# A change to a kernel

A Trainium2 kernel in raw Bass for eight cores. Each change is traced through the code before it is run; then its result is given, and at the end why.

## The inputs

From the reference program:

~~~python
kernel_name = 'mk_hybrid_d2_jaxref_1024_d737d4'
~~~

The reference program's inputs, by name, type and shape, before any split over the cores:

~~~text
L0_attn_a_x: float32 [8, 2048, 1024]
L0_attn_a_W_qkv: float32 [3072, 1024]
L0_attn_a_W_out: float32 [1024, 1024]
L0_attn_a_b_out: float32 [1024]
L0_attn_b_W_q: float32 [1024, 1024]
L0_attn_b_W_k: float32 [1024, 1024]
L0_attn_b_W_v: float32 [1024, 1024]
L0_attn_b_W_o: float32 [1024, 1024]
L0_attn_b_k_lod1: float32 [64, 2048]
L0_attn_b_v_lod1: float32 [64, 2048]
L0_attn_b_k_lod2: float32 [64, 2048]
L0_attn_b_v_lod2: float32 [64, 2048]
L0_ffn_w12: float32 [8, 2048, 1024]
L0_ffn_w3: float32 [8, 1024, 1024]
L0_ffn_shared_w1: float32 [4096, 1024]
L0_ffn_shared_w2: float32 [4096, 1024]
L0_ffn_shared_w3: float32 [1024, 4096]
L0_ffn_router_w: float32 [8, 1024]
L0_ffn_expert_bias: float32 [8]
L1_attn_a_W_DQ: float32 [1024, 32]
L1_attn_a_b_DQ: float32 [32]
L1_attn_a_W_UQ: float32 [32, 1024]
L1_attn_a_b_UQ: float32 [1024]
L1_attn_a_W_DKV: float32 [1024, 32]
L1_attn_a_b_DKV: float32 [32]
L1_attn_a_W_UK: float32 [32, 1024]
L1_attn_a_b_UK: float32 [1024]
L1_attn_a_W_UV: float32 [32, 1024]
L1_attn_a_b_UV: float32 [1024]
L1_attn_a_W_QR: float32 [32, 256]
L1_attn_a_b_QR: float32 [256]
L1_attn_a_W_KR: float32 [1024, 32]
L1_attn_a_b_KR: float32 [32]
L1_attn_a_W_O: float32 [1024, 1024]
L1_attn_a_b_O: float32 [1024]
L1_attn_b_Wq_w: float32 [1024, 1024]
L1_attn_b_Wq_b: float32 [1024]
L1_attn_b_Wk_w: float32 [1024, 1024]
L1_attn_b_Wk_b: float32 [1024]
L1_attn_b_Wv_w: float32 [1024, 1024]
L1_attn_b_Wv_b: float32 [1024]
L1_attn_b_Wo_w: float32 [1024, 1024]
L1_attn_b_Wo_b: float32 [1024]
L1_ffn_ln_gamma: float32 [1024]
L1_ffn_ln_beta: float32 [1024]
L1_ffn_mu: float32 [1024, 16, 16]
L1_ffn_scale: float32 [1]
L1_ffn_w1: float32 [16, 1024, 256]
L1_ffn_b1: float32 [16, 256]
L1_ffn_w2: float32 [16, 256, 1024]
L1_ffn_b2: float32 [16, 1024]
~~~

## The kernel

This version passes the check below. Parts that the changes do not touch are left out, as marked.

~~~python
import numpy as np
import ml_dtypes
from contextlib import ExitStack
import concourse.bass as bass
import concourse.mybir as mybir
from concourse.bass_utils import run_bass_kernel_spmd
F32 = mybir.dt.float32
BF16 = mybir.dt.bfloat16
AF = mybir.ActivationFunctionType
ALU = mybir.AluOpType
AX = mybir.AxisListType
BF = ml_dtypes.bfloat16
# ... lines 13 to 15 left out
DC = D // 128
# ... lines 17 to 22 left out
def prep_weights(I):
# ... lines 24 to 93 left out
    W["ones_col_bf"] = np.ones((128, 1), dtype=BF)
    W["ones_row"] = np.ones((1, 2048), np.float32)
    W["ones_row_bf"] = np.ones((1, 128), dtype=BF)
# ... lines 97 to 115 left out
    r = np.arange(128)[:, None]
    u = np.arange(4480)[None, :]
    dqk = u - BAND_OFF - r
    W["mask_band"] = ((dqk >= 0) & (dqk <= 511)).astype(BF)
    u2 = np.arange(4992)[None, :]
# ... lines 121 to 126 stand in the diff
    "ac_soft": "s_sq s_msq s_rl s_rn s_ml s_mr s_de s_ce s_gelu",
    "pe_sparse": "b_qk b_pi b_vm b_k1m b_s1 b_trm b_s b_av b_rp b_out b_mm",
    "ve_sparse": "b_one b_cos b_sin b_rot b_v b_k1 b_top b_sel b_selT b_mask b_rc b_cp b_o b_x b_mx b_m b_p b_b",
    "ac_sparse": "b_exp b_sq b_ln b_rt",
    "pe_latent": "l_cm l_qm l_vm l_s l_av l_out l_mm",
# ... lines 132 to 135 left out
class Prog:
    def __init__(self, nc, es, known):
        self.nc, self.es, self.known = nc, es, known
        self.sems, self.count, self.table = {}, {}, {}
        self.stage = None
# ... lines 141 to 146 left out
    def tick(self, signal, *key):
        name, s = self.sem(signal)
        step = 16 if signal.startswith("dma") else 1
        self.count[name] += step
        self.also(signal, *key)
        self.also(signal, "last")
        return s, step
    def also(self, signal, *key):
        self.table[(self.stage, signal) + key] = self.count[self.sem(signal)[0]]
    def seen(self, signal, *key):
        return self.sem(signal)[1], (self.known[(self.stage, signal) + key] if self.known else 1)
ENDS = {"pe": "end_pe", "ve": "end_ve", "ac": "end_ac", "po": "end_po", "sp": "end_sp"}
# ... lines 159 to 163 left out
class Mem:
    def __init__(self, P, W, io):
        nc = self.nc = P.nc
        self.hbm = {}
        for name, arr in W.items():
            dt = BF16 if arr.dtype == BF else F32
            self.hbm[name] = nc.dram_tensor(name, list(arr.shape), dt, kind="ExternalInput").ap()
        for name, shape, kind in io:
            self.hbm[name] = nc.dram_tensor(name, shape, F32, kind=kind).ap()
        self.n = 0
        self.xT = [self.sb(P.es, f"S_xT{i}", [128, N], F32) for i in range(DC)]
        self.yT = [self.sb(P.es, f"S_yT{i}", [128, N], BF16) for i in range(DC)]
        self.ident = self.sb(P.es, "S_ident", [128, 128], BF16)
        self.ones = self.sb(P.es, "S_ones", [128, 128], BF16)
        self.ones_row = self.sb(P.es, "S_ones_row", [1, 512], F32)
        self.tri = self.sb(P.es, "S_tri", [128, 128], BF16)
        self.eps = self.sb(P.es, "S_eps", [128, 1], F32)
    def sb(self, es, name, shape, dt):
        self.n += 1
        return es.enter_context(self.nc.sbuf_tensor(f"{name}_{self.n}", shape, dt))
    def ps(self, es, name, shape, dt):
        self.n += 1
        return es.enter_context(self.nc.psum_tensor(f"{name}_{self.n}", shape, dt))
class Stage:
    def __init__(self, P, M, es):
        self.P, self.M, self.es = P, M, es
    def sb(self, name, shape, dt, es=None):
        return self.M.sb(es or self.es, name, shape, dt)
    def ps(self, name, shape, dt, es=None):
        return self.M.ps(es or self.es, name, shape, dt)
    def pe(self, e):
        pass
    def ve(self, e):
        pass
    def ac(self, e):
        pass
    def po(self, e):
        pass
# ... lines 202 to 205 left out
def cols(nb):
    return slice(512 * nb, 512 * (nb + 1))
class Consts(Stage):
    def sp(self, e):
        P, M = self.P, self.M
        for i in range(DC):
            e.dma_start(out=M.xT[i][:], in_=M.hbm["xin"][128 * i:128 * (i + 1), :]
# ... lines 213 to 219 left out
    def ve(self, e):
        e.memset(self.M.eps[:], 1e-5)
        e.memset(self.M.ones[:], 1.0)
class Store(Stage):
    def sp(self, e):
        P, M = self.P, self.M
        for i in range(DC):
            e.dma_start(out=M.hbm["xout"][128 * i:128 * (i + 1), :], in_=M.xT[i][:]
# ... lines 228 to 233 stand in the diff
        self.half = src is S.M.yT
        self.xb = [S.sb(f"nxb{i}", [128, 512], BF16, es) for i in range(4)]
        self.sq = [S.sb(f"nsq{i}", [128, 512], BF16, es) for i in range(4)]
        self.xm = [S.sb(f"nxm{i}", [128, 512], F32, es) for i in range(3)]
        self.mean = S.sb("nmean", [128, 512], F32, es)
        self.msq = S.sb("nmsq", [128, 512], F32, es)
        self.rs = S.sb("nrs", [128, 512], F32, es)
    def key(self, *k):
        return (self.tag,) + k
    def pe(self, e, nb):
# ... lines 244 to 259 stand in the diff
        if not self.half:
# ... lines 261 to 340 stand in the diff
        self.cfg, self.causal = cfg, cfg["causal"]
        self.vt = self.sb("avt", [128, NT, 1024], BF16)
        self.kt = [self.sb(f"akt{i}", [128, N], BF16) for i in range(2)]
        self.wqk = [[self.sb(f"awqk{i}{j}", [128, DC, 128], BF16) for j in range(2)]
                    for i in range(2)]
# ... lines 346 to 349 left out
        self.nb_t = self.sb("anbt", [128, 8], F32)
        self.nbias = [self.sb(f"anb{i}", [128, 1], F32) for i in range(2)]
        self.qa = [self.sb(f"aqa{i}", [128, N], BF16) for i in range(4)]
        self.psum = self.ps("aps", [128, 8 * 512], F32)
# ... lines 354 to 360 stand in the diff
        self.s_sb = self.sb("assb", [128, 512], F32)
        self.qa += [self.sb(f"aqb{i}", [128, N], BF16) for i in range(4)]
        self.steps = []
        for pr in range(8):
# ... lines 365 to 373 left out
        for nb in range(4):
# ... lines 375 to 381 left out
    def fill(self, pr):
# ... lines 383 to 390 left out
        yield ("bias", pr + 1)
# ... lines 392 to 428 left out
                f[piece] = len(f)
        return f
    def qk_dst(self, pr, j, nb):
        return (self.qa[pr] if j == 0 else self.kt[pr % 2])[:, cols(nb)]
    def pe(self, e):
        P, M, cfg = self.P, self.M, self.cfg
        head = list(self.head())
        for nb in range(5):
            if nb < 4:
                self.norm.pe(e, nb)
            for hb, g, what in head:
                if hb != nb - 1:
                    continue
# ... lines 442 to 448 stand in the diff
                    for i in range(DC):
                        ins = e.matmul(b, M.yT[i][:, 128 * nt:128 * (nt + 1)],
                                       self.wvo[:, i, 512 * h:512 * h + 512],
                                       start=(i == 0), stop=(i == DC - 1))
                    ins.then_inc(*P.tick("a_hmm", g))
                else:
                    j = what[2]
                    e.wait_ge(*P.seen(f"dma_w{'qk'[j]}0", 0))
                    for i in range(DC):
                        ins = e.matmul(b, self.wqk[0][j][:, i, :], M.yT[i][:, cols(hb)],
# ... lines 459 to 465 left out
        for what, *k in self.order():
            if what == "score":
                self.pe_score(e, *k)
            elif what == "av":
                self.pe_av(e, *k)
            elif what == "qk":
# ... lines 472 to 477 left out
                ins = e.matmul(self.bank[6 + f % 2], self.wqk[pr % 2][j][:, i, :],
                               M.yT[i][:, cols(nb)], start=(i == 0), stop=(i == DC - 1))
# ... lines 480 to 483 left out
            elif what == "bound":
                self.pe_bound(e, *k, fills)
            elif what == "out":
# ... lines 487 to 496 left out
    def pe_bound(self, e, pr, j, nb, fills):
        P = self.P
# ... lines 499 to 501 left out
        e.matmul(self.bank[6 + f % 2], self.M.ones[:], self.nb_sq[:], start=True, stop=True
                 )._wait_ge(*P.seen("a_nsq", pr, j, nb)).then_inc(*P.tick("a_fmm", f))
    def pe_score(self, e, t):
        P = self.P
# ... lines 506 to 521 left out
    def pe_av(self, e, t):
        P = self.P
# ... lines 524 to 536 left out
        for h in range(2):
            ins = e.matmul(self.bank[5][64 * h:64 * h + 64, q0:512], self.M.ones[:, 0:64],
                           pb[:, h, q0:512], start=first, stop=last)
        ins.then_inc(*P.tick("a_av", t))
    def ve(self, e):
        P, M, cfg = self.P, self.M, self.cfg
# ... lines 543 to 545 left out
        for nb in range(5):
            if nb < 4:
                self.norm.ve(e, nb)
            for hb, g, what in head:
                if hb != nb - 1:
                    continue
                b = self.bank[g % 4]
                if what[0] == "v":
                    nt, h = what[1:]
# ... lines 555 to 558 left out
                    else:
                        if g == 0:
                            e.wait_ge(*P.seen("dma_bv", "last"))
                        e.tensor_tensor(dst, b, self.bv[:, 512 * h:512 * h + 512], ALU.add
                                        )._wait_ge(*P.seen("a_hmm", g)).then_inc(*P.tick("a_hev", g))
                else:
                    j = what[2]
                    self.ve_qk(e, 0, j, hb, b)._wait_ge(*P.seen("a_hmm", g)
                                                        ).then_inc(*P.tick("a_hev", g))
                    P.also("a_hev", "qk", j, hb)
# ... lines 569 to 576 stand in the diff
        self.ve_bias(e, 0)
        for what, *k in self.order():
            if what == "score":
                t = k[0]
                pr, qb, kt, first, last = self.steps[t]
# ... lines 582 to 587 left out
            elif what == "av":
# ... lines 589 to 598 left out
            elif what == "qk" and k[3] == DC - 1:
# ... lines 600 to 606 left out
            elif what == "bound":
                self.ve_bound(e, *k, fills)
            elif what == "bias":
                self.ve_bias(e, k[0])
            elif what == "out" and k[2] == DC - 1:
# ... lines 612 to 615 left out
                e.scalar_tensor_tensor(M.xT[oc][:, cols(qb)], self.bank[6 + f % 2],
                                       self.bcols[:, 16 + oc:17 + oc], M.xT[oc][:, cols(qb)],
                                       ALU.add, ALU.add)._wait_ge(*P.seen("a_fmm", f)
# ... lines 619 to 621 left out
    def ve_qk(self, e, pr, j, nb, b):
        s = self.cfg["scale"] if j == 0 else 1.0
        if self.cfg.get("bq_col"):
            return e.tensor_scalar(self.qk_dst(pr, j, nb), b,
                                   self.bcols[:, 8 * j + pr:8 * j + pr + 1], s, ALU.add, ALU.mult)
        return e.tensor_scalar_mul(self.qk_dst(pr, j, nb), b, s)
    def ve_bound(self, e, pr, j, nb, fills):
        P = self.P
# ... lines 630 to 639 left out
    def ve_bias(self, e, pr):
        P, t = self.P, self.nb_t
# ... lines 642 to 646 left out
        if pr >= 2:
            e.wait_ge(*P.seen("a_exp", (pr - 1) * self.per_pair - 1))
        e.tensor_scalar(self.nbias[pr % 2][:], t[:, 4:5], -1.0, -2.0, ALU.mult, ALU.add
                        )._wait_ge(*P.seen("a_root", pr)).then_inc(*P.tick("a_nb", pr))
    def ac(self, e):
# ... lines 652 to 659 stand in the diff
                self.ac_bias(e, k[0])
            elif what == "score":
                t = k[0]
                pr, qb, kt, first, last = self.steps[t]
                q0 = self.lo(qb, kt)
# ... lines 665 to 670 left out
                e.activation(self.pt[t % 3][:, :, q0:512], sc[:, :, q0:512], AF.Exp,
                             bias=self.nbias[pr % 2][:, 0:1])._wait_ge(*P.seen("a_s", t)
                                                                       ).then_inc(*P.tick("a_exp", t))
    def ac_bias(self, e, pr):
        P, t = self.P, self.nb_t
        e.activation(t[:, 3:4], t[:, 2:3], AF.Ln)._wait_ge(*P.seen("a_mm", pr)
                                                           ).then_inc(*P.tick("a_ln", pr))
        e.activation(t[:, 4:5], t[:, 3:4], AF.Exp, scale=0.5)._wait_ge(*P.seen("a_ln", pr)
                                                                       ).then_inc(*P.tick("a_root", pr))
    def po(self, e):
        P, M, cfg = self.P, self.M, self.cfg
        for h in range(2):
            c0 = cfg["voff"] + 512 * h
            e.dma_start(out=self.wvo[:, :, 512 * h:512 * h + 512],
                        in_=wide(M.hbm[cfg["wv"]])[:, :, c0:c0 + 512]).then_inc(*P.tick(f"dma_wv{h}"))
        self.load_qk(e, 0)
        self.load_qk(e, 1)
        for nb in range(4):
# ... lines 689 to 695 stand in the diff
        e.wait_ge(*P.seen("a_hmm", 39))
        for h in range(2):
            e.dma_start(out=self.wvo[:, 4 * h:4 * h + 4, :],
                        in_=wide(M.hbm[cfg["wo"]])[:, 4 * h:4 * h + 4, :]).then_inc(*P.tick("dma_wo"))
        for pr in range(2, 8):
# ... lines 701 to 703 left out
        P, M, cfg = self.P, self.M, self.cfg
# ... lines 705 to 711 left out
        P, M, cfg = self.P, self.M, self.cfg
# ... lines 713 to 719 left out
class Experts(Stage):
    def __init__(self, P, M, es):
        super().__init__(P, M, es)
# ... lines 723 to 736 left out
        p = self.ps("mps", [128, 8 * 512], F32)
# ... lines 738 to 743 left out
        P, M = self.P, self.M
# ... lines 745 to 748 left out
        P, M = self.P, self.M
# ... lines 750 to 754 left out
    def po(self, e):
        P, M = self.P, self.M
# ... lines 757 to 780 left out
    def pe(self, e):
        P, M = self.P, self.M
        e.wait_ge(*P.seen("dma_mr", "last"))
        e.wait_ge(*P.seen("dma_mc", "last"))
        for nt in range(NT):
            if nt > 0:
                e.wait_ge(*P.seen("m_sig", nt - 1))
            for i in range(DC):
                ins = e.matmul(self.prt, M.yT[i][:, 128 * nt:128 * (nt + 1)], self.router[:, i, :],
# ... lines 790 to 795 left out
        for ex in range(12):
# ... lines 797 to 803 left out
            for cc in range(8):
# ... lines 805 to 807 left out
                for nb in range(4):
# ... lines 809 to 812 left out
                    for i in range(DC):
                        ins = e.matmul(b[0], w[:, i, 0:128], M.yT[i][:, cols(nb)],
# ... lines 815 to 818 left out
                    for i in range(DC):
                        ins = e.matmul(b[1], w[:, i, 128:256], M.yT[i][:, cols(nb)],
# ... lines 821 to 832 left out
    def ac(self, e):
        P = self.P
        for nt in range(NT):
            if nt > 0:
                e.wait_ge(*P.seen("m_gate", nt - 1))
            e.activation(self.sc1[:], self.prt, AF.Sigmoid)._wait_ge(*P.seen("m_rt", nt)
                                                                     ).then_inc(*P.tick("m_sig", nt))
        for j in range(384):
            if j >= 2:
                e.wait_ge(*P.seen("m_u", j - 2))
            e.activation(self.silu[j % 2][:], self.pa[j % 2][0], AF.Silu)._wait_ge(
                *P.seen("m_h1", j)).then_inc(*P.tick("m_silu", j))
    def ve(self, e):
        P, M = self.P, self.M
# ... lines 847 to 861 left out
        for ex in range(12):
# ... lines 863 to 878 left out
            for q in range(32):
                dcb, nb = q // 4, q % 4
                x = M.xT[dcb][:, cols(nb)]
# ... lines 882 to 885 left out
class Bound:
    def __init__(self, S, banks, tag):
        self.S, self.P, self.M, self.banks, self.tag = S, S.P, S.M, banks, tag
        self.sq = [S.sb(f"bnsq{i}", [128, 512], BF16) for i in range(2)]
        self.mx = S.sb("bnmx", [128, 8], F32)
        self.t = S.sb("bnt", [128, 8], F32)
        self.out = S.sb("bnout", [128, 2], F32)
# ... lines 893 to 899 left out
    def pe(self, e, g, pair):
        P, tag = self.P, self.tag
        for n, j, nb, tl, first, last in self.tiles(pair):
            rows = tl.shape[0]
            grp = 4 * j + nb
            if first and grp >= 2:
                e.wait_ge(*P.seen(tag + "_mx", g, grp - 2))
            e.matmul(self.banks[grp % 2], self.M.ones[0:rows, :], self.sq[n % 2][0:rows, :],
                     start=first, stop=last)._wait_ge(*P.seen(tag + "_sq", g, n)
                                                      ).then_inc(*P.tick(tag + "_mm", g, n))
    def ac(self, e, g, pair):
        P, tag = self.P, self.tag
        for n, j, nb, tl, first, last in self.tiles(pair):
            rows = tl.shape[0]
            if n >= 2:
                e.wait_ge(*P.seen(tag + "_mm", g, n - 2))
            e.activation(self.sq[n % 2][0:rows, :], tl[:, cols(nb)], AF.Square
                         ).then_inc(*P.tick(tag + "_sq", g, n))
        t = self.t
        e.activation(t[:, 3:4], t[:, 2:3], AF.Ln)._wait_ge(*P.seen(tag + "_p", g)
                                                           ).then_inc(*P.tick(tag + "_ln", g))
        e.activation(t[:, 4:5], t[:, 3:4], AF.Exp, scale=0.5)._wait_ge(
            *P.seen(tag + "_ln", g)).then_inc(*P.tick(tag + "_rt", g))
    def ve(self, e, g, pair):
        P, tag, t = self.P, self.tag, self.t
        for n, j, nb, tl, first, last in self.tiles(pair):
            if last:
                grp = 4 * j + nb
                e.tensor_reduce(self.mx[:, grp:grp + 1], self.banks[grp % 2], AX.X, ALU.max
                                )._wait_ge(*P.seen(tag + "_mm", g, n)).then_inc(*P.tick(tag + "_mx", g, grp))
        e.tensor_reduce(t[:, 0:1], self.mx[:, 0:4], AX.X, ALU.max)._wait_ge(
            *P.seen(tag + "_mx", g, 7))
        e.tensor_reduce(t[:, 1:2], self.mx[:, 4:8], AX.X, ALU.max).then_inc(*P.tick(tag + "_m", g))
        e.tensor_mul(t[:, 2:3], t[:, 0:1], t[:, 1:2])._wait_ge(*P.seen(tag + "_m", g)
                                                               ).then_inc(*P.tick(tag + "_p", g))
        e.tensor_scalar(self.out[:, 0:1], t[:, 4:5], -1.0, -2.0, ALU.mult, ALU.add)._wait_ge(
            *P.seen(tag + "_rt", g)).then_inc(*P.tick(tag + "_b", g, "q"))
        e.tensor_scalar(self.out[:, 1:2], self.out[:, 0:1], -NBIG, None, ALU.add)._wait_ge(
            *P.seen(tag + "_b", g, "q")).then_inc(*P.tick(tag + "_b", g))
class SparseAttention(Stage):
    def __init__(self, P, M, es):
        super().__init__(P, M, es)
# ... lines 942 to 960 left out
        p = self.ps("bps", [128, 8 * 512], F32)
# ... lines 962 to 975 left out
        P, M = self.P, self.M
# ... lines 977 to 981 left out
    def po(self, e):
        P, M = self.P, self.M
        e.dma_start(out=self.kl[:], in_=M.hbm["l0b_klod1gT2"]).then_inc(*P.tick("dma_bkl"))
        for g in range(4):
            e.dma_start(out=self.cos[:, 0:N], in_=M.hbm["rope_cos2"]).then_inc(*P.tick("dma_cs", g))
            e.dma_start(out=self.sin[:], in_=M.hbm["rope_sin2"]).then_inc(*P.tick("dma_cs", g))
            for n, k in enumerate("qkv"):
                e.dma_start(out=self.w[n][:], in_=wide(M.hbm[f"l0b_w{k}T"])[:, :, 256 * g:256 * g + 256]
                            ).then_inc(*P.tick(f"dma_bw{k}", g))
            e.dma_start(out=self.wo[:], in_=wide(M.hbm["l0b_woT"])[:, 2 * g:2 * g + 2, :]
                        ).then_inc(*P.tick("dma_bwo", g))
            meet(P, e, "po", (g, "a"))
            e.dma_start(out=self.cos[:], in_=M.hbm["mask_band"][:, 1536:3712]).then_inc(*P.tick("dma_bm", g))
            e.dma_start(out=self.sin[:], in_=M.hbm["mask_step"][:, 1920:3968]).then_inc(*P.tick("dma_bm", g))
            for tag in "bc":
                meet(P, e, "po", (g, tag))
# ... lines 998 to 1002 left out
    def pe(self, e):
        P, M = self.P, self.M
        e.wait_ge(*P.seen("dma_bcst", "last"))
        e.wait_ge(*P.seen("dma_bkl", "last"))
        for g in range(4):
            for n, j, oc, nb in self.qk_blocks():
# ... lines 1009 to 1011 left out
                for i in range(DC):
                    ins = e.matmul(self.bank[n % 2], self.w[j][:, i, 128 * oc:128 * (oc + 1)],
                                   M.yT[i][:, cols(nb)], start=(i == 0), stop=(i == DC - 1))
# ... lines 1015 to 1020 left out
            for nt in range(NT):
                e.wait_ge(*(P.seen("b_v", g, nt - 2) if nt >= 2 else P.seen("b_sin", g, 15)))
                for i in range(DC):
                    ins = e.matmul(self.bank[nt % 2][:, 0:256], M.yT[i][:, 128 * nt:128 * (nt + 1)],
# ... lines 1025 to 1072 left out
        P = self.P
# ... lines 1074 to 1084 left out
        P, M = self.P, self.M
# ... lines 1086 to 1098 left out
    def ac(self, e):
        P = self.P
        for g in range(4):
            meet(P, e, "ac", (g, "a"))
            self.bound.ac(e, g, (self.qr, self.kr))
            meet(P, e, "ac", (g, "b"))
            for n, (h, qb, kt, kind, first, last) in enumerate(self.units):
                if n >= 2:
                    e.wait_ge(*P.seen("b_av", g, n - 2))
                c = 0 if kind == "band" else 1
                e.activation(self.pt[n % 2][:], self.bank[n % 2], AF.Exp,
                             bias=self.bound.out[:, c:c + 1])._wait_ge(*P.seen("b_s", g, n)
                                                                       ).then_inc(*P.tick("b_exp", g, n))
            meet(P, e, "ac", (g, "c"))
    def ve(self, e):
        P, M = self.P, self.M
        e.memset(self.va[:, :, :, 64:65], 1.0).then_inc(*P.tick("b_one"))
        e.wait_ge(*P.seen("b_one"))
        for g in range(4):
            e.wait_ge(*P.seen("dma_cs", g))
            for n, j, oc, nb in self.qk_blocks():
                dst = (self.qr, self.kr)[j][oc][:, cols(nb)]
                s = 0.125 if j == 0 else 1.0
                e.scalar_tensor_tensor(dst, self.bank[n % 2], s, self.cos[:, cols(nb)], ALU.mult, ALU.mult
# ... lines 1123 to 1125 left out
                e.scalar_tensor_tensor(self.qs[:, cols(nb)], self.bank[n % 2], s, self.sin[:, cols(nb)],
                                       ALU.mult, ALU.mult).then_inc(*P.tick("b_sin", g, n))
# ... lines 1128 to 1155 left out
            meet(P, e, "ve", (g, "a"))
            self.bound.ve(e, g, (self.qr, self.kr))
            meet(P, e, "ve", (g, "b"))
            e.wait_ge(*P.seen("dma_bm", g))
            for n, (h, qb, kt, kind, first, last) in enumerate(self.units):
# ... lines 1161 to 1166 left out
                if last:
                    jq, ti, ro = 4 * h + qb, h // 2, 64 * (h % 2)
                    o = jq % 2
                    rs = slice(512 * o, 512 * o + 512)
                    if jq >= 2:
                        e.wait_ge(*P.seen("b_rp", g, jq - 2))
                    e.reciprocal(self.row[0:1, rs], self.bank[2 + o][64:65, :])._wait_ge(
# ... lines 1174 to 1176 left out
                    e.tensor_copy(self.rec[:, rs], self.bank[4 + o][0:64, :])._wait_ge(
                        *P.seen("b_rp", g, jq)).then_inc(*P.tick("b_cp", g, jq))
                    e.tensor_mul(self.ao[ti][ro:ro + 64, cols(qb)], self.bank[2 + o][0:64, :], self.rec[:, rs]
                                 )._wait_ge(*P.seen("b_cp", g, jq)).then_inc(*P.tick("b_o", g, jq))
            for q in range(32):
                x = M.xT[q // 4][:, cols(q % 4)]
                e.tensor_add(x, x, self.bank[6 + q % 2])._wait_ge(*P.seen("b_out", g, q)
                                                                  ).then_inc(*P.tick("b_x", g, q))
            meet(P, e, "ve", (g, "c"))
class LatentAttention(Stage):
    SCALE = float(1.0 / np.sqrt(160.0))
    def __init__(self, P, M, es):
        super().__init__(P, M, es)
# ... lines 1190 to 1210 left out
        p = self.ps("lps", [128, 8 * 512], F32)
# ... lines 1212 to 1215 left out
        P, M = self.P, self.M
# ... lines 1217 to 1224 left out
    def po(self, e):
        P, M = self.P, self.M
        for n, nm in enumerate(("l1a_wdq", "l1a_wdkv", "l1a_wkr")):
            e.dma_start(out=self.wd[:, :, 32 * n:32 * n + 32], in_=wide(M.hbm[nm])
                        ).then_inc(*P.tick("dma_lw"))
        for dst, nm in ((self.wuq, "l1a_wuq"), (self.wuk, "l1a_wuk"), (self.wuv, "l1a_wuv_aug"),
                        (self.wqr, "l1a_wqr")):
            e.dma_start(out=dst[:], in_=M.hbm[nm]).then_inc(*P.tick("dma_lw"))
        for g in range(4):
            e.dma_start(out=self.wo[:], in_=wide(M.hbm["l1a_wo"])[:, 2 * g:2 * g + 2, :]
                        ).then_inc(*P.tick("dma_lwo", g))
            for tag in "abc":
                meet(P, e, "po", (g, tag))
    def pe(self, e):
        P, M = self.P, self.M
        e.wait_ge(*P.seen("dma_lw", "last"))
        for n in range(12):
# ... lines 1242 to 1244 left out
            for i in range(DC):
                ins = e.matmul(self.bank[n % 2][0:32, :], self.wd[:, i, 32 * jj:32 * jj + 32],
                               M.yT[i][:, cols(nb)], start=(i == 0), stop=(i == DC - 1))
# ... lines 1248 to 1292 left out
        P = self.P
# ... lines 1294 to 1300 left out
    def pe_av(self, e, g, n):
        P, M = self.P, self.M
# ... lines 1303 to 1308 left out
        e.matmul(self.bank[4 + jq % 2], M.ones[:], self.pt[n % 2][:],
                 start=(kt == 0), stop=(kt == NT - 1)).then_inc(*P.tick("l_av", g, n))
    def ac(self, e):
        P = self.P
        for g in range(4):
            meet(P, e, "ac", (g, "a"))
            self.bound.ac(e, g, (self.qc + self.qr, self.kc + [self.kr]))
            meet(P, e, "ac", (g, "b"))
            for n in range(len(self.units)):
                if n >= 2:
                    e.wait_ge(*P.seen("l_av", g, n - 2))
                e.activation(self.pt[n % 2][:], self.bank[n % 2], AF.Exp, bias=self.bound.out[:, 0:1]
                             )._wait_ge(*P.seen("l_s", g, n)).then_inc(*P.tick("l_exp", g, n))
            meet(P, e, "ac", (g, "c"))
    def ve(self, e):
        P, M, SC = self.P, self.M, self.SCALE
# ... lines 1325 to 1327 left out
        for n in range(12):
            jj, nb = n // 4, n % 4
            dst = (self.cq, self.ckv, self.kr)[jj][0:32, cols(nb)]
            e.tensor_scalar(dst, self.bank[n % 2][0:32, :], self.bd[:, jj:jj + 1], None, ALU.add
                            )._wait_ge(*P.seen("l_cm", n)).then_inc(*P.tick("l_c", n))
        for g in range(4):
            for n in range(20):
                b, nb = self.bank[n % 2], n % 4
                e.wait_ge(*P.seen("l_qm", g, n))
                if n < 16:
                    oc = (n // 4) % 2
                    dst, bias, s = ((self.qc, self.buq, SC) if n < 8 else (self.kc, self.buk, 1.0))
                    c = 2 * g + oc
                    e.tensor_scalar(dst[oc][:, cols(nb)], b, bias[:, c:c + 1], s, ALU.add, ALU.mult
                                    ).then_inc(*P.tick("l_q", g, n))
                else:
                    e.tensor_scalar(self.qr[0][:, cols(nb)], b[0:32, :], self.bqr[0:32, g:g + 1], SC,
                                    ALU.add, ALU.mult)
                    e.tensor_scalar(self.qr[1][:, cols(nb)], b[32:64, :], self.bqr[32:64, g:g + 1], SC,
                                    ALU.add, ALU.mult).then_inc(*P.tick("l_q", g, n))
# ... lines 1348 to 1350 left out
            meet(P, e, "ve", (g, "a"))
            self.bound.ve(e, g, (self.qc + self.qr, self.kc + [self.kr]))
            meet(P, e, "ve", (g, "b"))
            for jq in range(8):
                h, qb, o = jq // 4, jq % 4, jq % 2
                rs = self.rec[:, 512 * o:512 * o + 512]
                if jq >= 2:
                    e.wait_ge(*P.seen("l_o", g, jq - 2))
                e.reciprocal(rs, self.bank[4 + o])._wait_ge(*P.seen("l_av", g, 16 * jq + 15)
                                                            ).then_inc(*P.tick("l_rc", g, jq))
                e.tensor_mul(self.ao[h][:, cols(qb)], self.bank[2 + o], rs)._wait_ge(
                    *P.seen("l_rc", g, jq)).then_inc(*P.tick("l_o", g, jq))
            for q in range(32):
                x = M.xT[q // 4][:, cols(q % 4)]
                e.tensor_add(x, x, self.bank[6 + q % 2])._wait_ge(*P.seen("l_out", g, q)
                                                                  ).then_inc(*P.tick("l_x", g, q))
            meet(P, e, "ve", (g, "c"))
class SoftExperts(Stage):
    TAGS = ("n2", "log", "tr", "xn", "slot", "exp", "so")
    def __init__(self, P, M, es):
        super().__init__(P, M, es)
        self.gcol = self.sb("sgc", [128, 8], F32)
        self.bcol = self.sb("sbc", [128, 8], F32)
        self.scale = self.sb("ssc", [128, 1], F32)
# ... lines 1375 to 1384 left out
        self.one = self.sb("sone", [128, 1], BF16)
        p = self.ps("sps", [128, 8 * 512], F32)
        self.bank = [p[:, cols(i)] for i in range(8)]
        self.half = [p[:, 512 * i:512 * i + 64].bitcast(BF16) for i in range(8)]
# ... lines 1389 to 1395 stand in the diff
            self.ctok = self.sb("sct", [128, 256], F32, a)
            self.ctb = self.sb("sctb", [128, 256], BF16, a)
        with ExitStack() as a:
            self.xnt = [self.sb(f"sxn{i}", [128, 1024], BF16, a) for i in range(NT)]
# ... lines 1400 to 1405 left out
    def sp(self, e):
        P, M = self.P, self.M
        for dst, nm in ((self.gcol[:], "sm_gamma_col"), (self.bcol[:], "sm_beta_col")):
            e.dma_start(out=dst, in_=M.hbm[nm]).then_inc(*P.tick("dma_sc"))
        e.dma_start(out=self.scale[:], in_=M.hbm["sm_scale"].broadcast_to([128, 1])
# ... lines 1411 to 1420 left out
    def po(self, e):
        P, M = self.P, self.M
        e.dma_start(out=self.mu[:], in_=wide(M.hbm["sm_mu"])).then_inc(*P.tick("dma_smu"))
        for nb in range(4):
            self.norm.po(e, nb)
        for tag in self.TAGS[:5]:
            meet(P, e, "po", tag)
        for ex in range(16):
            if ex:
                e.wait_ge(*P.seen("s_y", ex - 1))
            e.dma_start(out=self.w1[:], in_=wide(M.hbm["sm_w1"][ex])).then_inc(*P.tick("dma_sw1", ex))
            e.dma_start(out=self.w2[:], in_=wide(M.hbm["sm_w2"][ex])).then_inc(*P.tick("dma_sw2", ex))
        for tag in self.TAGS[5:]:
            meet(P, e, "po", tag)
    def pe(self, e):
        P, M, bank = self.P, self.M, self.bank
        for nb in range(4):
            self.norm.pe(e, nb)
        meet(P, e, "pe", "n2")
        for n in range(32):
# ... lines 1441 to 1443 left out
            e.matmul(bank[nb % 2], M.ones[:], self.sq[n % 2][:], start=(i == 0), stop=(i == 7)
# ... lines 1445 to 1451 left out
        for n in range(8):
# ... lines 1453 to 1455 left out
            for i in range(DC):
                ins = e.matmul(bank[4 + n % 2], self.mu[:, i, 128 * a:128 * (a + 1)], M.yT[i][:, cols(nb)],
# ... lines 1458 to 1476 left out
        for n in range(128):
# ... lines 1478 to 1480 left out
            e.transpose(self.half[n % 4], M.yT[dc][:, 128 * nt:128 * (nt + 1)], M.ident[:]
# ... lines 1482 to 1533 left out
    def ac(self, e):
        P, M = self.P, self.M
        for nb in range(4):
            self.norm.ac(e, nb)
        meet(P, e, "ac", "n2")
        for n in range(32):
# ... lines 1540 to 1542 left out
            e.activation(self.sq[n % 2][:], M.yT[i][:, cols(nb)], AF.Square).then_inc(*P.tick("s_sq", n))
        e.wait_ge(*P.seen("dma_smu", "last"))
        for i in range(DC):
            if i >= 2:
                e.wait_ge(*P.seen("s_mm", i - 2))
            e.activation(self.musq[i % 2][:], self.mu[:, i, :], AF.Square).then_inc(*P.tick("s_msq", i))
        for nb in range(4):
            r = self.rn[:, cols(nb)]
            e.activation(r, r, AF.Ln)._wait_ge(*P.seen("s_g", nb)).then_inc(*P.tick("s_rl", nb))
            e.activation(r, r, AF.Exp, scale=-0.5)._wait_ge(*P.seen("s_rl", nb)).then_inc(*P.tick("s_rn", nb))
        c = self.col
        e.activation(c[:, 0:2], c[:, 0:2], AF.Ln)._wait_ge(*P.seen("s_mg")).then_inc(*P.tick("s_ml"))
        e.activation(c[:, 0:2], c[:, 0:2], AF.Exp, scale=-0.5)._wait_ge(*P.seen("s_ml")).then_inc(*P.tick("s_mr"))
        for a in range(2):
            e.activation(self.disp[a][:], self.logT[a][:], AF.Exp, bias=c[:, 2 + a:3 + a],
                         accum_out=c[:, 4 + a:5 + a])._wait_ge(*P.seen("s_dn", a)).then_inc(*P.tick("s_de", a))
        meet(P, e, "ac", "log")
        for nt in range(NT):
            if nt:
                e.wait_ge(*P.seen("s_t3", nt - 1, 1))
            e.activation(self.ctb[:], self.ctok[:], AF.Exp, bias=c[:, 6:7], accum_out=c[:, 7:8]
                         )._wait_ge(*P.seen("s_cm", nt)).then_inc(*P.tick("s_ce", nt))
        for tag in ("tr", "xn", "slot"):
            meet(P, e, "ac", tag)
# ... lines 1567 to 1571 left out
        for tag in ("exp", "so"):
            meet(P, e, "ac", tag)
    def ve(self, e):
        P, M, bank, c = self.P, self.M, self.bank, self.col
        e.wait_ge(*P.seen("dma_sc", "last"))
        e.memset(self.one[:], 1.0)
        for nb in range(4):
            self.norm.ve(e, nb)
        meet(P, e, "ve", "n2")
        for nb in range(4):
# ... lines 1582 to 1586 left out
        e.tensor_scalar_mul(self.rmu[:, 0:2], c[:, 0:2], self.scale[:, 0:1])._wait_ge(
            *P.seen("s_mr")).then_inc(*P.tick("s_rmu"))
        e.wait_ge(*P.seen("s_rmu"))
        for n in range(8):
            a, nb = n // 4, n % 4
            e.wait_ge(*P.seen("s_rn", nb))
            e.scalar_tensor_tensor(self.logT[a][:, cols(nb)], bank[4 + n % 2], self.rmu[:, a:a + 1],
                                   self.rn[:, cols(nb)], ALU.mult, ALU.mult)._wait_ge(
# ... lines 1595 to 1605 left out
        meet(P, e, "ve", "log")
# ... lines 1607 to 1625 left out
        meet(P, e, "ve", "tr")
# ... lines 1627 to 1630 left out
        meet(P, e, "ve", "xn")
# ... lines 1632 to 1634 left out
        meet(P, e, "ve", "slot")
# ... lines 1636 to 1645 left out
        meet(P, e, "ve", "exp")
# ... lines 1647 to 1650 left out
        meet(P, e, "ve", "so")
        for n in range(32):
            x = M.xT[n // 4][:, cols(n % 4)]
            e.tensor_add(x, x, bank[4 + n % 2])._wait_ge(*P.seen("s_out", n)).then_inc(*P.tick("s_x", n))
L0A_CFG = dict(nh=16, scale=1.0 / 32.0, causal=False,
# ... lines 1656 to 1658 left out
L1B_CFG = dict(nh=16, scale=1.0 / 32.0, causal=True,
# ... lines 1660 to 1663 left out
def parts(step):
# ... lines 1665 to 1668 left out
    return [LayerNorm, {"moe": Experts, "l0b": SparseAttention, "l1a": LatentAttention,
                        "smoe": SoftExperts}[step]]
def emit(nc, W, steps, known):
    with ExitStack() as es:
        P = Prog(nc, es, known)
        M = Mem(P, W, [("xin", [D, N], "ExternalInput"), ("xout", [D, N], "ExternalOutput")])
        block = es.enter_context(nc.Block())
        makers = [Consts] + [m for s in steps for m in parts(s)] + [Store]
        for n, make in enumerate(makers):
            P.stage = n
            with ExitStack() as mem:
                S = make(P, M, mem)
# ... lines 1681 to 1686 left out
                block.tensor(run(S.pe, "pe"))
                block.vector(run(S.ve, "ve"))
                block.scalar(run(S.ac, "ac"))
                block.gpsimd(run(S.po, "po"))
                block.sync(run(S.sp, "sp"))
# ... lines 1692 to 1712 left out
~~~

## The check

Each version is built for the chip and then run in the instruction-level simulator with its race detector on. The run must end, and the outputs must be finite and agree with the reference within bounds. A version can fail by a data race, a semaphore race, a deadlock, NaN or inf, wrong values, a read of memory that it has not written, or a refusal by the build. The simulator fills memory that was never written with NaN and refuses most reads of bytes that still belong to an earlier tile.

## Change 1, to the kernel above

~~~diff
--- before.py
+++ after.py
@@ -121,6 +121,10 @@
     W["mask_step"] = ((u2 - STEP_OFF - r) >= 0).astype(BF)
     return W
 CARRIED = {
+    "ac_norm": "n_sq n_mean n_msq n_ln n_rs gn_sq gn_msq gn_ln gn_rs",
+    "ve_norm": "n_xb n_xd n_var n_y gn_xb gn_mean gn_var gn_y gn_xg",
+    "pe_norm": "n_sum gn_sum gn_sqsum",
+    "po_norm": "n_xm gn_xm",
     "pe_soft": "s_ss s_mm s_lm s_t1 s_t2 s_t3 s_tx s_sm s_h s_ht s_y s_tS s_out",
     "ve_soft": "s_g s_mg s_rmu s_log s_dm s_dn s_dr s_dd s_dt s_ct s_cx s_cm s_cr s_cn s_cb s_xn s_si "
                "s_hT s_soT s_SO s_x",
@@ -228,6 +232,117 @@
                         ).then_inc(*P.tick("dma_out"))
         e.wait_ge(*P.seen("dma_out", "last"))
 class Norm:
+    def __init__(self, S, banks, es):
+        self.S, self.P, self.M = S, S.P, S.M
+        self.banks = banks
+        self.xb = [S.sb(f"nxb{i}", [128, 512], BF16, es) for i in range(4)]
+        self.sq = [S.sb(f"nsq{i}", [128, 512], BF16, es) for i in range(4)]
+        self.xm = [S.sb(f"nxm{i}", [128, 512], F32, es) for i in range(4)]
+        self.mean = S.sb("nmean", [128, 512], F32, es)
+        self.msq = S.sb("nmsq", [128, 512], F32, es)
+        self.var = S.sb("nvar", [128, 512], F32, es)
+    def pe(self, e, nb):
+        P, M = self.P, self.M
+        bsum, bsq = self.banks[nb % 2]
+        if nb >= 2:
+            e.wait_ge(*P.seen("n_y", DC * (nb - 2) + 7))
+        for i in range(DC):
+            k = DC * nb + i
+            e.wait_ge(*(P.seen("n_sq", k) if i % 2 else P.seen("n_xb", k)))
+            e.matmul(bsum, M.ones[:], self.xb[k % 4][:], start=(i == 0), stop=(i == DC - 1))
+            e.matmul(bsq, M.ones[:], self.sq[k % 4][:], start=(i == 0), stop=(i == DC - 1)
+                     )._wait_ge(*P.seen("n_sq", k)).then_inc(*P.tick("n_sum", k))
+    def ve_in(self, e, nb, part):
+        P, M = self.P, self.M
+        for i in range(4 * part, 4 * part + 4, 2):
+            k = DC * nb + i
+            if k >= 4:
+                e.wait_ge(*P.seen("n_sum", k - 4))
+            e.tensor_copy(self.xb[k % 4][:], M.xT[i][:, cols(nb)]).then_inc(*P.tick("n_xb", k))
+    def ve(self, e, nb):
+        P, M = self.P, self.M
+        bsum, bsq = self.banks[nb % 2]
+        if nb == 0:
+            self.ve_in(e, 0, 0)
+            self.ve_in(e, 0, 1)
+        if nb < 3:
+            self.ve_in(e, nb + 1, 0)
+        if nb > 0:
+            e.wait_ge(*P.seen("n_rs", nb - 1))
+        e.scalar_tensor_tensor(self.var[:], bsq, 1.0 / 1024.0, self.msq[:], ALU.mult, ALU.subtract
+                               )._wait_ge(*P.seen("n_msq", nb)).then_inc(*P.tick("n_var", nb))
+        if nb < 3:
+            self.ve_in(e, nb + 1, 1)
+        e.wait_ge(*P.seen("n_rs", nb))
+        for what, i in (("sub", 0), ("sub", 2), ("y", 0), ("y", 1), ("sub", 4), ("y", 2), ("y", 3),
+                        ("sub", 6), ("y", 4), ("y", 5), ("y", 6), ("y", 7)):
+            k = DC * nb + i
+            xm = self.xm[k % 4][:]
+            if what == "sub":
+                if k >= 4:
+                    e.wait_ge(*P.seen("n_y", k - 4))
+                e.scalar_tensor_tensor(xm, bsum, -1.0 / 1024.0, M.xT[i][:, cols(nb)], ALU.mult, ALU.add
+                                       ).then_inc(*P.tick("n_xd", k))
+            else:
+                e.tensor_mul(M.yT[i][:, cols(nb)], xm, bsq)._wait_ge(
+                    *P.seen("n_xm" if i % 2 else "n_xd", k)).then_inc(*P.tick("n_y", k))
+    def ac_in(self, e, nb, part):
+        P, M = self.P, self.M
+        for i in range(4 * part, 4 * part + 4):
+            k = DC * nb + i
+            if k >= 4:
+                e.wait_ge(*P.seen("n_sum", k - 4))
+            x = M.xT[i][:, cols(nb)]
+            if i % 2:
+                e.activation(self.xb[k % 4][:], x, AF.Copy)
+            e.activation(self.sq[k % 4][:], x, AF.Square).then_inc(*P.tick("n_sq", k))
+    def ac(self, e, nb):
+        P = self.P
+        bsum, bsq = self.banks[nb % 2]
+        if nb == 0:
+            self.ac_in(e, 0, 0)
+            self.ac_in(e, 0, 1)
+        if nb < 3:
+            self.ac_in(e, nb + 1, 0)
+        if nb > 0:
+            e.wait_ge(*P.seen("n_xm", DC * nb - 1))
+            e.wait_ge(*P.seen("n_var", nb - 1))
+        e.activation(self.msq[:], bsum, AF.Square, scale=1.0 / 1024.0)._wait_ge(
+            *P.seen("n_sum", DC * nb + 7)).then_inc(*P.tick("n_msq", nb))
+        e.activation(self.mean[:], bsum, AF.Copy, scale=1.0 / 1024.0).then_inc(*P.tick("n_mean", nb))
+        e.activation(self.var[:], self.var[:], AF.Ln, bias=self.M.eps[:, 0:1])._wait_ge(
+            *P.seen("n_var", nb)).then_inc(*P.tick("n_ln", nb))
+        e.activation(bsq, self.var[:], AF.Exp, scale=-0.5)._wait_ge(
+            *P.seen("n_ln", nb)).then_inc(*P.tick("n_rs", nb))
+        if nb < 3:
+            self.ac_in(e, nb + 1, 1)
+    def po(self, e, nb):
+        P, M = self.P, self.M
+        e.wait_ge(*P.seen("n_mean", nb))
+        for i in range(1, DC, 2):
+            k = DC * nb + i
+            if k >= 4:
+                e.wait_ge(*P.seen("n_y", k - 4))
+            e.tensor_sub(self.xm[k % 4][:], M.xT[i][:, cols(nb)], self.mean[:]).then_inc(*P.tick("n_xm", k))
+class LayerNorm(Stage):
+    def __init__(self, P, M, es):
+        super().__init__(P, M, es)
+        p = self.ps("lnp", [128, 4 * 512], F32)
+        b = [p[:, cols(i)] for i in range(4)]
+        self.norm = Norm(self, [(b[0], b[1]), (b[2], b[3])], es)
+    def pe(self, e):
+        for nb in range(4):
+            self.norm.pe(e, nb)
+    def ve(self, e):
+        for nb in range(4):
+            self.norm.ve(e, nb)
+    def ac(self, e):
+        for nb in range(4):
+            self.norm.ac(e, nb)
+    def po(self, e):
+        for nb in range(4):
+            self.norm.po(e, nb)
+class NormGB:
     def __init__(self, S, src, banks, es, gb=None, tag=""):
         self.S, self.P, self.M = S, S.P, S.M
         self.src, self.banks, self.gb, self.tag = src, banks, gb, tag
@@ -244,16 +359,16 @@
         P, M = self.P, self.M
         bsum, bsq = self.banks[nb % 2]
         if nb >= 2:
-            e.wait_ge(*P.seen("n_var", *self.key(nb - 2)))
+            e.wait_ge(*P.seen("gn_var", *self.key(nb - 2)))
         for i in range(DC):
             k = DC * nb + i
             x = self.src[i][:, cols(nb)] if self.half else self.xb[k % 4][:]
             if not self.half:
-                e.wait_ge(*P.seen("n_xb", *self.key(k)))
+                e.wait_ge(*P.seen("gn_xb", *self.key(k)))
             e.matmul(bsum, M.ones[:], x, start=(i == 0), stop=(i == DC - 1)
-                     ).then_inc(*P.tick("n_sum", *self.key(k)))
+                     ).then_inc(*P.tick("gn_sum", *self.key(k)))
             e.matmul(bsq, M.ones[:], self.sq[k % 4][:], start=(i == 0), stop=(i == DC - 1)
-                     )._wait_ge(*P.seen("n_sq", *self.key(k))).then_inc(*P.tick("n_sqsum", *self.key(k)))
+                     )._wait_ge(*P.seen("gn_sq", *self.key(k))).then_inc(*P.tick("gn_sqsum", *self.key(k)))
     def ve(self, e, nb):
         P, M = self.P, self.M
         bsum, bsq = self.banks[nb % 2]
@@ -261,80 +376,62 @@
             for i in range(DC):
                 k = DC * nb + i
                 if k >= 4:
-                    e.wait_ge(*P.seen("n_sum", *self.key(k - 4)))
+                    e.wait_ge(*P.seen("gn_sum", *self.key(k - 4)))
                 e.tensor_copy(self.xb[k % 4][:], self.src[i][:, cols(nb)]
-                              ).then_inc(*P.tick("n_xb", *self.key(k)))
+                              ).then_inc(*P.tick("gn_xb", *self.key(k)))
         if nb > 0:
-            e.wait_ge(*P.seen("n_xm", *self.key(DC * nb - 1)))
-            e.wait_ge(*P.seen("n_msq", *self.key(nb - 1)))
+            e.wait_ge(*P.seen("gn_xm", *self.key(DC * nb - 1)))
+            e.wait_ge(*P.seen("gn_msq", *self.key(nb - 1)))
         e.tensor_scalar_mul(self.mean[:], bsum, 1.0 / 1024.0
-                            )._wait_ge(*P.seen("n_sum", *self.key(DC * nb + 7))
-                                       ).then_inc(*P.tick("n_mean", *self.key(nb)))
-        e.wait_ge(*P.seen("n_sqsum", *self.key(DC * nb + 7)))
+                            )._wait_ge(*P.seen("gn_sum", *self.key(DC * nb + 7))
+                                       ).then_inc(*P.tick("gn_mean", *self.key(nb)))
+        e.wait_ge(*P.seen("gn_sqsum", *self.key(DC * nb + 7)))
         if nb > 0:
-            e.wait_ge(*P.seen("n_y", *self.key(DC * nb - 1)))
+            e.wait_ge(*P.seen("gn_y", *self.key(DC * nb - 1)))
         e.scalar_tensor_tensor(self.rs[:], bsq, 1.0 / 1024.0, self.msq[:], ALU.mult, ALU.subtract
-                               )._wait_ge(*P.seen("n_msq", *self.key(nb))
-                                          ).then_inc(*P.tick("n_var", *self.key(nb)))
-        e.wait_ge(*P.seen("n_rs", *self.key(nb)))
+                               )._wait_ge(*P.seen("gn_msq", *self.key(nb))
+                                          ).then_inc(*P.tick("gn_var", *self.key(nb)))
+        e.wait_ge(*P.seen("gn_rs", *self.key(nb)))
         for i in range(DC):
             k = DC * nb + i
             y = M.yT[i][:, cols(nb)]
             xm = self.xm[k % 3][:]
             if self.gb is None:
-                e.tensor_mul(y, xm, self.rs[:])._wait_ge(*P.seen("n_xm", *self.key(k))
-                                                         ).then_inc(*P.tick("n_y", *self.key(k)))
+                e.tensor_mul(y, xm, self.rs[:])._wait_ge(*P.seen("gn_xm", *self.key(k))
+                                                         ).then_inc(*P.tick("gn_y", *self.key(k)))
             else:
                 g, b = self.gb
                 e.scalar_tensor_tensor(xm, xm, g[:, i:i + 1], self.rs[:], ALU.mult, ALU.mult
-                                       )._wait_ge(*P.seen("n_xm", *self.key(k))
-                                                  ).then_inc(*P.tick("n_xg", *self.key(k)))
+                                       )._wait_ge(*P.seen("gn_xm", *self.key(k))
+                                                  ).then_inc(*P.tick("gn_xg", *self.key(k)))
                 e.tensor_scalar(y, xm, b[:, i:i + 1], None, ALU.add
-                                )._wait_ge(*P.seen("n_xg", *self.key(k))
-                                           ).then_inc(*P.tick("n_y", *self.key(k)))
+                                )._wait_ge(*P.seen("gn_xg", *self.key(k))
+                                           ).then_inc(*P.tick("gn_y", *self.key(k)))
     def ac(self, e, nb):
         P = self.P
         for i in range(DC):
             k = DC * nb + i
             if k >= 4:
-                e.wait_ge(*P.seen("n_sqsum", *self.key(k - 4)))
+                e.wait_ge(*P.seen("gn_sqsum", *self.key(k - 4)))
             e.activation(self.sq[k % 4][:], self.src[i][:, cols(nb)], AF.Square
-                         ).then_inc(*P.tick("n_sq", *self.key(k)))
+                         ).then_inc(*P.tick("gn_sq", *self.key(k)))
         if nb > 0:
-            e.wait_ge(*P.seen("n_var", *self.key(nb - 1)))
+            e.wait_ge(*P.seen("gn_var", *self.key(nb - 1)))
         e.activation(self.msq[:], self.mean[:], AF.Square)._wait_ge(
-            *P.seen("n_mean", *self.key(nb))).then_inc(*P.tick("n_msq", *self.key(nb)))
+            *P.seen("gn_mean", *self.key(nb))).then_inc(*P.tick("gn_msq", *self.key(nb)))
         e.activation(self.rs[:], self.rs[:], AF.Ln, bias=self.M.eps[:, 0:1])._wait_ge(
-            *P.seen("n_var", *self.key(nb))).then_inc(*P.tick("n_ln", *self.key(nb)))
+            *P.seen("gn_var", *self.key(nb))).then_inc(*P.tick("gn_ln", *self.key(nb)))
         e.activation(self.rs[:], self.rs[:], AF.Exp, scale=-0.5)._wait_ge(
-            *P.seen("n_ln", *self.key(nb))).then_inc(*P.tick("n_rs", *self.key(nb)))
+            *P.seen("gn_ln", *self.key(nb))).then_inc(*P.tick("gn_rs", *self.key(nb)))
     def po(self, e, nb):
         P = self.P
-        e.wait_ge(*P.seen("n_mean", *self.key(nb)))
+        e.wait_ge(*P.seen("gn_mean", *self.key(nb)))
         for i in range(DC):
             k = DC * nb + i
             if k >= 3:
-                e.wait_ge(*P.seen("n_y", *self.key(k - 3)))
+                e.wait_ge(*P.seen("gn_y", *self.key(k - 3)))
             e.tensor_sub(self.xm[k % 3][:], self.src[i][:, cols(nb)], self.mean[:]
-                         ).then_inc(*P.tick("n_xm", *self.key(k)))
-class LayerNorm(Stage):
-    def __init__(self, P, M, es):
-        super().__init__(P, M, es)
-        p = self.ps("lnp", [128, 4 * 512], F32)
-        b = [p[:, cols(i)] for i in range(4)]
-        self.norm = Norm(self, M.xT, [(b[0], b[1]), (b[2], b[3])], es)
-    def pe(self, e):
-        for nb in range(4):
-            self.norm.pe(e, nb)
-    def ve(self, e):
-        for nb in range(4):
-            self.norm.ve(e, nb)
-    def ac(self, e):
-        for nb in range(4):
-            self.norm.ac(e, nb)
-    def po(self, e):
-        for nb in range(4):
-            self.norm.po(e, nb)
+                         ).then_inc(*P.tick("gn_xm", *self.key(k)))
 class Attention(Stage):
     def __init__(self, P, M, es, cfg):
         super().__init__(P, M, es)
@@ -354,7 +451,7 @@
         self.bank = [self.psum[:, cols(i)] for i in range(8)]
         with ExitStack() as les:
             b = self.bank
-            self.norm = Norm(self, M.xT, [(b[4], b[5]), (b[6], b[7])], les)
+            self.norm = Norm(self, [(b[4], b[5]), (b[6], b[7])], les)
             self.bv = self.sb("abv", [128, 1024], F32, les) if cfg.get("bv_row") else None
         self.pt = [self.sb(f"apt{i}", [128, 2, 512], BF16) for i in range(3)]
         self.o_sb = self.sb("aosb", [128, 512], F32)
@@ -442,7 +539,7 @@
                 b = self.bank[g % 4]
                 if g >= 4:
                     e.wait_ge(*P.seen("a_hev", g - 4))
-                e.wait_ge(*P.seen("n_y", "", DC * hb + 7))
+                e.wait_ge(*P.seen("n_y", DC * hb + 7))
                 if what[0] == "v":
                     nt, h = what[1:]
                     e.wait_ge(*P.seen(f"dma_wv{h}", "last"))
@@ -569,8 +666,8 @@
         if cfg["add_y"]:
             e.wait_ge(*P.seen("a_xadd", "last"))
         fills = self.fills()
-        e.wait_ge(*P.seen("n_xm", "", 31))
-        e.wait_ge(*P.seen("n_rs", "", 3))
+        e.wait_ge(*P.seen("n_xm", 31))
+        e.wait_ge(*P.seen("n_rs", 3))
         for j in range(2):
             for nb in range(4):
                 self.ve_bound(e, 0, j, nb, fills)
@@ -652,8 +749,8 @@
         P = self.P
         for nb in range(4):
             self.norm.ac(e, nb)
-        e.wait_ge(*P.seen("n_y", "", 31))
-        e.wait_ge(*P.seen("n_xm", "", 31))
+        e.wait_ge(*P.seen("n_y", 31))
+        e.wait_ge(*P.seen("n_xm", 31))
         self.ac_bias(e, 0)
         for what, *k in self.order():
             if what == "bias":
@@ -689,7 +786,7 @@
             self.norm.po(e, nb)
         if cfg["add_y"]:
             for nb in range(4):
-                e.wait_ge(*P.seen("n_y", "", DC * nb + 7))
+                e.wait_ge(*P.seen("n_y", DC * nb + 7))
                 for i in range(DC):
                     e.tensor_add(M.xT[i][:, cols(nb)], M.xT[i][:, cols(nb)], M.yT[i][:, cols(nb)]
                                  ).then_inc(*P.tick("a_xadd"))
@@ -1389,7 +1486,7 @@
         self.psum = p
         with ExitStack() as a:
             b = self.bank
-            self.norm = Norm(self, M.yT, [(b[0], b[1]), (b[2], b[3])], a, (self.gcol, self.bcol), "2")
+            self.norm = NormGB(self, M.yT, [(b[0], b[1]), (b[2], b[3])], a, (self.gcol, self.bcol), "2")
             self.sq = [self.sb(f"ssq{i}", [128, 512], BF16, a) for i in range(2)]
             self.rn = self.sb("srn", [128, N], F32, a)
             self.disp = [self.sb(f"sdp{i}", [128, N], BF16, a) for i in range(2)]
~~~

### Trace

1. The hunks in order.
- `CARRIED`: adds `ac_norm`, `ve_norm`, `pe_norm` and `po_norm`, listing the new `n_*` and `gn_*` signals.
- New `Norm`: four `xb`, `sq` and `xm` slots, plus `mean`, `msq` and `var`. The inverse root goes into the PSUM bank `bsq`. Even `xb` and even `xm` are on Vector, odd `xb` on Scalar, odd `xm` on GpSimd. Input preparation for block nb+1 moves inside `ve(nb)` and `ac(nb)`.
- `LayerNorm`: moved and built with the new `Norm` on four banks.
- `NormGB`: the old class, with its signals renamed `gn_*`.
- `Attention`: new `Norm` on banks 4 to 7; the keys of `n_y`, `n_xm` and `n_rs` lose the `""`.
- `SoftExperts`: uses `NormGB`.

2. Names. `CARRIED` lists every signal ticked in the new class: `n_sq n_mean n_msq n_ln n_rs`, `n_xb n_xd n_var n_y`, `n_sum`, `n_xm`. The `gn_*` set matches the renamed ticks, including `gn_sqsum` and `gn_xg`. The new `Norm` ticks `P.tick("n_y", k)`, and Attention waits with `P.seen("n_y", DC * hb + 7)`. The keys agree. `n_xm` exists only for odd k, and the reads of 31 and `DC * nb - 1` are odd.

3. Operand legality. `e.activation(bsq, self.var[:], AF.Exp, ...)` writes fp32 to PSUM from Scalar; the Trainium skill's PSUM page allows four-byte writes there. `scalar_tensor_tensor(xm, bsum, ..., M.xT...)` and `tensor_mul(yT, xm, bsq)` each have one PSUM tensor input, within the limit that page gives for VectorE. GpSimd's `tensor_sub` reads `xT` and `mean`, both in SBUF. The arithmetic gives x minus mean, times the inverse root of the variance plus eps.

4. Slots of `xb` and `sq`. For k = 4, Vector waits `n_sum(0)`, which the second matmul of k = 0 raises. Matmuls complete in program order, so both reads of slot 0 are over. For k = 1, Scalar writes `xb[1]` by Copy with no increment, then Square raises `n_sq(1)`; PE waits `n_sq(1)` before reading `xb[1]`. Scalar is a strict FIFO, and the increment belongs to the later instruction. At k = 31 the slot is 3 and the wait is `n_sum(27)`, the same shape.

5. PSUM banks. Does Vector read `bsq` before its group ends? `n_var` waits `n_msq`, which waits `n_sum(8nb+7)`, raised by the last `bsq` matmul. Scalar overwrites `bsq` only behind `n_ln`, which waits `n_var`. Vector's `sub` reads `bsum` after `n_rs(nb)`, raised behind Scalar's two `bsum` reads in its queue. PE returns to the pair at nb+2 after `n_y(8nb+7)`, after the last reads of both banks. These accesses are ordered.

6. `xm`, `mean`, `msq`, `var`. GpSimd k = 5 waits `n_y(1)`; Vector k = 4 waits `n_y(0)`, already issued above it. `y(7)` needs `n_xm(7)`, which needs `n_y(3)`, earlier in Vector's list. At nb = 1, Scalar waits `n_xm(7)` before the new `mean` and `n_var(0)` before the new `msq`; Vector waits `n_rs(0)` before the new `var`. No cycle lies here.

7. `LayerNorm` alone. PE runs `norm.pe(0..3)` with nothing between. `ve(0)` prepares k = 8, 10 (waits `n_sum` 4, 6), then k = 12, 14 (waits 8, 10), which `pe(1)` supplies. `ve(1)` prepares k = 20, 22 against `n_sum` 16, 18, from `pe(2)`. `pe(2)` first waits `n_y(7)`, finished in `ve(0)`. `ve(2)` prepares k = 28, 30 against 24, 26 from `pe(3)`, which needs `n_y(15)` from `ve(1)`. The standalone stage proceeds.

8. Does the same lookahead proceed in `Attention`, where other work stands between the blocks? PE's order under `for nb in range(5)` is `norm.pe(0)`, `norm.pe(1)`, head items with `hb` 0, `norm.pe(2)`, head items with `hb` 1, and so on, by `if hb != nb - 1: continue`. Vector's order is `norm.ve(0)`, `norm.ve(1)`, evacuations for `hb` 0, `norm.ve(2)`.

9. Vector inside `norm.ve(1)`: `ve_in(2, 0)` waits `n_sum(12)` and `n_sum(14)`, raised by `pe(1)`. After `n_var(1)` comes `if nb < 3: self.ve_in(e, nb + 1, 1)`, whose first trip has i = 4 and k = 20 and so waits `n_sum(16)`. That value is the first tick of `norm.pe(2)`; on one semaphore, ticked once per k, it is 17 counted from the stage's start, while `pe(0)` and `pe(1)` give 16.

10. PE before `norm.pe(2)`: each head item has `if g >= 4: e.wait_ge(*P.seen("a_hev", g - 4))`. The printed wait on `a_hmm` 39 gives 40 items: 16 token tiles by two halves for V, plus Q and K for four blocks. The body of `head()` is left out. Tiles taken with their own column block give ten items per block, g = 0 to 9 for `hb` 0. At g = 4 PE needs `a_hev(0)`, which Vector raises only in the `hb` 0 evacuations, after `norm.ve(1)` returns.

11. The cycle: Vector waits `n_sum(16)`, behind PE's g = 4; PE waits `a_hev(0)`, behind Vector's `n_sum(16)`. Can another engine break it? `n_sum` is ticked only in `Norm.pe`, and the printed `a_hev` ticks are all in `ve`. An uneven `head()` would escape only with at most four items in each of blocks 0 and 1, since `ve(2)` waits `n_sum(24)` from `pe(3)` in the same way. Scalar's `ac_in(2, 1)` waits `n_sum(16)` too, so it stalls as well. The removed `ve(1)` took only k = 8 to 15 and waited no further than `n_sum(15)`, from `pe(1)`.

12. Remaining places. After the head, PE has waited `n_y(31)`, so its later use of banks 4 to 7 follows the last norm read. SBUF grows by one 2 KiB `xm` slot, small and inside `les`. `NormGB` keeps its old order.

13. The forecast is a hang: the lookahead in `ve(1)` needs a matmul that PE issues only after bank evacuations Vector has not reached. It holds on every schedule, since both queues are in order. The remaining doubt is the omitted `head()` grouping; the other suspicions closed.

Verdict before the run: it deadlocks (chance of passing: 5 in 100).

### Result

The version deadlocked.

~~~text
DeadlockException: Deadlock detected!
simulate(): machine quiescent with 5 timeline(s) still parked — deadlock:
  Core 0: PE waits for DVE, DVE waits for PE.
  Core 0: PE is stuck at I-184 (EventSemaphore, just before kernel.py:547): a_hev (Sem113) is 0 and must be >= 1. DVE I-6018 (TensorCopy, kernel.py:654) would add 1, but comes 21 instructions after I-5997, where DVE is stuck; 79 more instructions would add to it.
  Core 0: DVE is stuck at I-5997 (EventSemaphore, just before kernel.py:261): pe_norm (Sem109) is 16 and must be >= 17. PE I-253 (Matmult, kernel.py:253) would add 1, but comes 69 instructions after I-184, where PE is stuck; 367 more instructions would add to it.
  Core 0: ACT is stuck at I-6646 (EventSemaphore, just before kernel.py:298): pe_norm (Sem109) is 16 and must be >= 17. PE I-253 (Matmult, kernel.py:253) would add 1, but comes 69 instructions after I-184, where PE is stuck; 367 more instructions would add to it.
  Core 0: SP is stuck at I-7864 (EventSemaphore, just after kernel.py:812): end_pe (Sem100) is 1 and must be >= 2. PE I-5954 (Drain, just after kernel.py:590) would add 1, but comes 5770 instructions after I-184, where PE is stuck; 51 more instructions would add to it.
  Core 0: PL is stuck at I-7764 (EventSemaphore, just before kernel.py:326): ve_norm (Sem107) is 24 and must be >= 30. DVE I-5998 (TensorCopy, kernel.py:261) would add 1, but comes 1 instruction after I-5997, where DVE is stuck; 663 more instructions would add to it.
~~~

## Trying a fix

Steps 9 to 11 found it: `a_hev` 0 of 1 is PE at g = 4; `pe_norm` 16 of 17 is `n_sum(16)`, awaited by DVE and ACT; PL's `ve_norm` 30 is `n_y(9)`. Part 1 of each block must move into that block's own `ve` and `ac`, keeping part 0 ahead.

~~~diff
--- before.py
+++ after.py
@@ -265,5 +265,5 @@
         if nb == 0:
             self.ve_in(e, 0, 0)
-            self.ve_in(e, 0, 1)
+        self.ve_in(e, nb, 1)
         if nb < 3:
             self.ve_in(e, nb + 1, 0)
@@ -272,6 +272,4 @@
         e.scalar_tensor_tensor(self.var[:], bsq, 1.0 / 1024.0, self.msq[:], ALU.mult, ALU.subtract
                                )._wait_ge(*P.seen("n_msq", nb)).then_inc(*P.tick("n_var", nb))
-        if nb < 3:
-            self.ve_in(e, nb + 1, 1)
         e.wait_ge(*P.seen("n_rs", nb))
         for what, i in (("sub", 0), ("sub", 2), ("y", 0), ("y", 1), ("sub", 4), ("y", 2), ("y", 3),
@@ -302,5 +300,5 @@
         if nb == 0:
             self.ac_in(e, 0, 0)
-            self.ac_in(e, 0, 1)
+        self.ac_in(e, nb, 1)
         if nb < 3:
             self.ac_in(e, nb + 1, 0)
@@ -315,6 +313,4 @@
         e.activation(bsq, self.var[:], AF.Exp, scale=-0.5)._wait_ge(
             *P.seen("n_ln", nb)).then_inc(*P.tick("n_rs", nb))
-        if nb < 3:
-            self.ac_in(e, nb + 1, 1)
     def po(self, e, nb):
         P, M = self.P, self.M
~~~

Every `n_sum` wait inside `ve(nb)` and `ac(nb)` now stops at 8nb+7, which `pe(nb)` supplies, so Vector reaches the `hb` 0 evacuations before needing `pe(2)`. Semaphore targets are recounted from the new tick order, and no buffer is added. The slot guards stay. The remaining risk is a race or wrong value in the new `Norm`, or in the overlays after `les`, that the deadlock hid; the traced orderings make that unlikely. Chance of passing: 88 in 100.

The patched version passed the check.

The pass confirms that the wait cycle is gone in `Attention` and that the hidden races or wrong values the forecast allowed for did not appear; the patched version was not run on a chip. The patch cures the fault. It gives up preparing part 1 of the next block during the current one, for `LayerNorm` too, and keeps part 0. The order of PE's blocks in `Attention.pe` is another place.

## Why change 1 failed

The rule that decides the case: a wait cannot end when its only increments lie behind a mutual wait of two in-order queues. It comes from the code and the message. Before the change each `ve(nb)` and `ac(nb)` prepared only its own block, so PE could always reach the matmuls they waited for. A chip would hang too: the Trainium skill's page on debugging hangs lists unsatisfiable semaphore waits as a cause.

The trace in hindsight. Steps 9 to 11 decided it and hold. Step 10's ten items per block rested on the left-out `head()`; the result settles that PE meets an `a_hev` wait before `norm.pe(2)`, though not the full grouping. Step 11's Scalar stall is confirmed. The failing version never ran past the stall, so it did not test steps 4 to 6 there; the patched version runs the same slots, banks and guards to the end, with part 1 moved.

To carry over. When a change makes one engine's block routine prepare the next block, recheck every caller that puts other cross-engine waits between blocks: the producer engine must issue the next block's work that the preparation waits for before any wait that the prefetching engine satisfies later.
